# A change to a kernel

A Trainium2 kernel in raw Bass. Each change is traced through the code before it is run; then its result is given, and at the end why.

## The inputs

From the reference program:

~~~python
kernel_name = 'mk_gnn_resnorm_d4_gnn_r8_2c6a7d'
~~~

The reference program's inputs, by name, type and shape:

~~~text
x: float32 [12500, 32]
src: int32 [400000]
dst: int32 [400000]
edge_attr_2: float32 [400000, 2]
edge_attr_3: float32 [400000, 3]
edge_attr_5: float32 [400000, 5]
edge_weight: float32 [400000]
edge_weight1: float32 [400000, 1]
L0_gnn_W: float32 [6, 8, 8]
L1_gnn_weight: float32 [4, 4, 32, 32]
L2_gnn_g: float32 [32, 96]
L2_gnn_mu: float32 [3, 2]
L2_gnn_sigma: float32 [3, 2]
L2_gnn_root: float32 [32, 32]
L2_gnn_bias: float32 [32]
L3_gnn_w1: float32 [1, 64]
L3_gnn_b1: float32 [64]
L3_gnn_w2: float32 [64, 384]
L3_gnn_b2: float32 [384]
~~~

## The kernel

This version passes the check below. Parts that the changes do not touch are left out, as marked.

~~~python
import concourse.bass as bass
from concourse import mybir
from contextlib import ExitStack
import math
F32 = mybir.dt.float32
I32 = mybir.dt.int32
U32 = mybir.dt.uint32
BF16 = mybir.dt.bfloat16
ALU = mybir.AluOpType
ACT = mybir.ActivationFunctionType
AX = mybir.AxisListType
N, E = 12500, 400000
P = 128
TP = E // P
NP, NJ = 125, 100
T = 25
BODY = 5
IT = TP // (T * BODY)
# ... lines 19 to 21 left out
C6 = 0.40824830532073975
# ... lines 23 to 30 stand in the diff
Y1C = math.sqrt(3.0 / (4.0 * math.pi))
# ... lines 32 to 37 left out
BEFORE2 = {0: (4, 1), 1: (3, 1), 2: (0, 0), 3: (1, 0), 4: (2, 0)}
def nth3(i, k):
    return i * (1 if k == 2 else 2) + k // 3 + 1
def nth4(i, k):
    return i + 1 + k // 4
def nth2(i, k):
    return 2 * i + k // 2 + 1
class Count:
    def __init__(self, h):
        self.h, self.n, self.i, self.per, self.first = h, 0, None, 0, 0
    def up(self, by=1):
        self.n += by
        return self.h
# ... lines 51 to 53 left out
        self.i, self.per, self.first = i, per, self.n
    def leave(self, times):
        assert self.n - self.first == self.per, (self.n - self.first, self.per)
        self.n, self.i = self.first + times * self.per, None
def gnn_kernel(nc, x, src, dst, ea2, ea3, ea5, ew, ew1, W0, W1, G2, MU, SG, ROOT, BIAS, w1, b1, w2, b2, out):
    ctx = ExitStack()
    with ctx:
        ctx.enter_context(nc.allow_non_contiguous_dma(reason="small strided loads of weights and block heads"))
        def sb(name, shape, dt=F32):
            return ctx.enter_context(nc.sbuf_tensor("s_" + name, shape, dt))
        def dram(name, shape, dt=F32):
            return nc.dram_tensor("d_" + name, shape, dt, kind="Internal").ap()
        sems = {}
        def sem(name):
            if name not in sems:
                sems[name] = ctx.enter_context(nc.semaphore("m_" + name))
            return sems[name]
        scan_d = dram("scan", [E, 32])
        T0_d = dram("t0", [N, 128])
        X1_d = dram("x1", [N, 32])
        inj_d = dram("inj", [E + N, 32])
# ... lines 75 to 81 stand in the diff
        mask = sb("mask", [P, TP])
# ... lines 83 to 91 stand in the diff
        cnt = sb("cnt", [P, NJ])
        rc = sb("rc", [P, NJ])
        mean = sb("mean", [P, NJ])
        var = sb("var", [P, NJ])
        sd = sb("sd", [P, NJ])
        ident = sb("ident", [P, P])
# ... lines 98 to 114 left out
        ARENA = 34700
        arena = sb("arena", [P, ARENA])
        class Carve:
            def __init__(self, at=0):
                self.at = at
            def __call__(self, n, dt=F32):
                o = self.at
                self.at += n
                assert self.at <= ARENA, self.at
                v = arena[:, o:o + n]
                return v if dt == F32 else v.bitcast(dt)
        psall = ctx.enter_context(nc.psum_tensor("psall", [P, 4096], F32))
        ps = [psall[:, 512 * i:512 * i + 512] for i in range(8)]
        dv = Count(sem("dv"))
# ... lines 129 to 131 left out
        idle2 = sem("idle2")
        mk = {}
        barriers = {}
        def barrier(e, name):
            n = barriers[name] = barriers.get(name, 0) + 1
            e.drain().then_inc(sem("bar"), 1)
            e.wait_ge(sem("bar"), 5 * n)
            e.sem_inc(idle2 if name == "sync" else idle, 1)
# ... lines 140 to 142 left out
        src_v = src.rearrange("(p t) -> p t", p=P)
        dst_v = dst.rearrange("(p t) -> p t", p=P)
        dblk = dst.rearrange("(a b) -> a b", a=NB)
        r3 = lambda a: a[0:NP, :].rearrange("p (j c) -> p j c", c=32)
        bj = lambda a: a[0:NP, :].unsqueeze(2).to_broadcast([NP, NJ, 32])
        C5 = NB // P
        cv = Carve()
# ... lines 150 to 159 left out
        for layer in (0, 2):
# ... lines 161 to 163 left out
        cv = Carve()
# ... lines 165 to 177 left out
        iop = ps[7][:, 256:381]
        iob = iop.unsqueeze(1).to_broadcast([P, 5, 125])
        R5s = psall[:, 0:640].rearrange("p (s b) -> p s b", s=5)[:, :, 0:125]
# ... lines 181 to 193 stand in the diff
        class Spread:
            pass
        S1 = Spread()
        S1.inj = [cv(32 * T) for _ in range(4)]
        S1.at = [cv(2 * T) for _ in range(4)]
        S1.si = [cv(32 * (T + 1)) for _ in range(2)]
        S1.so = [cv(32 * (T + 1)) for _ in range(2)]
        S1.siv = [a.rearrange("p (f t) -> p f t", f=32) for a in S1.si]
        S1.sov = [a.rearrange("p (f t) -> p f t", f=32) for a in S1.so]
# ... lines 203 to 208 left out
        S1.adr = [cv(T, U32) for _ in range(4)]
        S1.pq, S1.pi, S1.pa = cv(T), cv(T, I32), cv(T)
        S1.wt, S1.wl = cv(128), cv(128)
        assert cv.at <= TOP
        S1.tv = ps[7][:, 0:4 * T]
        S1.cen = ps[7][:, 200:204]
# ... lines 215 to 220 stand in the diff
        for layer in range(3):
# ... lines 222 to 234 stand in the diff
            L.mr = psall[:, 2048:2048 + 32 * (T + 1)]
            L.row = [cv(32 * T) for _ in range(2)]
            L.siv = [a.rearrange("p (f t) -> p f t", f=32) for a in L.si]
# ... lines 238 to 245 stand in the diff
                o = L.poff
                L.poff += T * n
                assert L.poff <= 512, L.poff
                return ps[6][:, o:o + T * n].rearrange("p (t c) -> p t c", t=T)
            def tmp(n, L=L):
                o = L.off
                L.off += T * n
                assert L.off <= L.sm.shape[1], L.off
                return L.sm[:, o:o + T * n].rearrange("p (t c) -> p t c", t=T)
            if layer == 2:
                L.YS = [cv(T * 9) for _ in range(3)]
# ... lines 257 to 265 stand in the diff
                L.dirs = [cv(T * 3) for _ in range(3)]
        cv = Carve()
        L3 = Layer()
        L3.gb = [cv(T * 32).rearrange("p (t c) -> p t c", t=T) for _ in range(4)]
        L3.idx = [cv(T, U32) for _ in range(4)]
        L3.fr = [cv(T * 9) for _ in range(2)]
        L3.HS = [cv(P * T) for _ in range(2)]
        L3.ds = [cv(P * T) for _ in range(2)]
        L3.sif, L3.sof, L3.mrf = ([cv(32 * (T + 1)) for _ in range(2)] for _ in range(3))
        L3.si, L3.so, L3.mr = ([a.rearrange("p (f t) -> p f t", f=32) for a in b] for b in (L3.sif, L3.sof, L3.mrf))
        L3.sit = [a[:, :, 1:T + 1].rearrange("p f t -> p t f") for a in L3.si]
        L3.row = [cv(32 * T) for _ in range(2)]
# ... lines 278 to 289 left out
        def tt(i, k):
            return i * (T * BODY) + k * T
        def after(e):
            e.wait_ge(dv.h, dv.now())
# ... lines 294 to 420 left out
        def vector_split_src(e):
# ... lines 422 to 425 left out
            e.tensor_scalar(ntrib, tri[:, :], -1.0, 1.0, ALU.mult, ALU.add).then_inc(dv.up(), 1)
# ... lines 427 to 435 stand in the diff
            e.tensor_copy(hb_.rearrange("p (s b) -> p s b", s=5), R5s).then_inc(dv.up(), 1)
            after(e)
            e.tensor_reduce(tot, hv.rearrange("p s b -> p b s"), AX.X, ALU.add).then_inc(dv.up(), 1)
# ... lines 439 to 453 left out
            for f in range(5):
# ... lines 455 to 457 left out
                e.tensor_copy(hv[:, f], bst).then_inc(dv.up(), 1)
                after(e)
                e.tensor_copy(bst, tot).then_inc(dv.up(), 1)
            mk["starts"] = dv.n
            e.wait_ge(sem("po_tid"), 1)
            e.tensor_copy(tid[0:NP], tid_i[0:NP]).then_inc(dv.up(), 1)
# ... lines 464 to 491 stand in the diff
        def v1(c, name):
            return c * PER1 + (mk["base1"] + ST[name])
        def vector_chunk1(e, c, i, k):
            s4, s2 = k % 4, k % 2
            n0 = dv.n
            def up(ins, name=None):
                ins.then_inc(dv.up(), 1)
                if name:
                    ST[name] = dv.n - n0
            def prev():
# ... lines 502 to 511 left out
            def row(q):
# ... lines 513 to 573 left out
        def vector_spread(e):
            e.memset(S1.mrv[:, :, 0:1], 0.0).then_inc(dv.up(), 1)
            e.tensor_copy(S1.cen, cst[:, 0:4]).then_inc(dv.up(), 1)
            for a in range(2):
                e.memset(S1.so[a], 0.0).then_inc(dv.up(), 1)
# ... lines 579 to 581 left out
            with e.Fori(0, 31) as i:
# ... lines 583 to 588 stand in the diff
                    xr[0:NP, 0:NJ * 32].rearrange("p (j c) -> p j c", c=32), xs[0:NP, :].rearrange("p (j c) -> p j c", c=32),
                    biasg[0:NP, :].unsqueeze(1).to_broadcast([NP, NJ, 32]), ALU.add).then_inc(dv.up(), 1)
# ... lines 591 to 598 left out
        def vector_layer0(e, L, i, k):
            s, s2 = k % 3, k % 2
# ... lines 601 to 642 left out
            mk[0, "g", k] = dv.n
# ... lines 644 to 657 stand in the diff
            a3 = L.dirs[s].rearrange("p (t d) -> p t d", d=3)
            n_ = Y[:, :, 0]
            SQ, n2, sg, rs, rxy, sx, fa, fb = L.SQ, L.n2, L.sg, L.rs, L.rxy, L.sx, L.fa, L.fb
            e.wait_ge(sem(f"dr2_{s}"), nth3(i, k) * 16)
# ... lines 662 to 695 left out
        def vector_layer2(e, L, i, k):
            s, s2 = k % 3, k % 2
# ... lines 698 to 728 left out
        def vector_chunk3(e, c, i, k):
            begin, ends = not isinstance(i, str), i is not None
            i_ = 0 if i is None else i
            s4, s2, p2 = k % 4, k % 2, (k - 1) % 2
            up = lambda ins: ins.then_inc(dv.up(), 1)
            prev = lambda n: e.wait_ge(dv.h, v3(c, n))
# ... lines 735 to 820 left out
        def vector_edges3(e):
# ... lines 822 to 830 left out
            assert dv.n == v3(1, 0), (dv.n, v3(1, 0))
            with e.Fori(0, 31) as i:
                for k in range(1, 5):
                    vector_chunk3(e, i * 4 + k, i, k)
                    vector_groups3(e, i * 4 + k)
# ... lines 836 to 871 stand in the diff
                so_ = L3.so[0] if layer == 3 else layers[layer].sov[(BODY - 1) % 2]
                e.tensor_copy(tails[:, :].unsqueeze(2), so_[:, :, T:T + 1]).then_inc(dv.up(), 1)
                mk[layer, "tails"] = dv.n
                e.memset(agg[0:NP, :], 0.0).then_inc(dv.up(), 1)
                e.wait_ge(sem(f"pe_tail{layer}"), 1)
                e.wait_ge(sem(f"frow{layer}"), 16)
                e.tensor_tensor(frow[:, :], frow[:, :], ps[7][:, 0:32], ALU.add).then_inc(dv.up(), 1)
# ... lines 879 to 881 left out
            else:
# ... lines 883 to 890 stand in the diff
            else:
                e.tensor_tensor(xs[0:NP, :], xs[0:NP, :], agg[0:NP, :], ALU.add).then_inc(dv.up(), 1)
            after(e)
            e.tensor_reduce(mean[0:NP, :], r3(xs), AX.X, ALU.add).then_inc(dv.up(), 1)
            after(e)
            e.tensor_scalar(mean[0:NP, :], mean[0:NP, :], 1.0 / 32, None, ALU.mult).then_inc(dv.up(), 1)
# ... lines 897 to 910 left out
        def vector_program(e):
# ... lines 912 to 918 left out
            vector_edges(e, 0)
            vector_ends_of(e, 0)
# ... lines 921 to 927 stand in the diff
            barrier(e, "vector")
            vector_edges(e, 2)
# ... lines 930 to 964 left out
        def scalar_chunk1(e, c, i, k):
            i_ = 0 if i is None else i
            s4, s2 = k % 4, k % 2
# ... lines 968 to 984 left out
        def scalar_spread(e):
            e.sem_inc(sem("p1_b"), 2)
            e.sem_inc(sem("p1_si"), 4)
            e.sem_inc(sem("p1_x"), 1)
            barrier(e, "scalar")
            e.wait_ge(sem("ld_wt1"), 64)
            e.activation(S1.wt.rearrange("p (o a) -> p o a", a=4), S1.wl.rearrange("p (a o) -> p o a", a=4), ACT.Copy).then_inc(sem("p1_w"), 1)
            scalar_chunk1(e, 0, None, 0)
# ... lines 993 to 1004 stand in the diff
            e.activation(L.n2, L.n2, ACT.Sqrt).then_inc(sem("ac_n2"), 1)
            e.wait_ge(dv.h, i * per + mk[2, "gs", k])
            e.activation(L.GSP, L.GS, ACT.Exp, scale=-0.5).then_inc(sem("ac_gs"), 1)
        def scalar_hidden3(e, i, k, c):
            s2 = k % 2
            e.wait_ge(sem(f"ds3_{s2}"), nth2(i, k) * 16)
            e.wait_ge(sem("pe_r"), c * 25 + 25)
            e.activation(L3.HS[s2][0:64], L3.ds[s2][0:64], ACT.Relu, scale=w1c[:, 0:1], bias=w1c[:, 1:2]).then_inc(sem("ac_h"), 1)
        def scalar_frames3(e, i, k):
            s2 = k % 2
            e.wait_ge(sem(f"fr3_{s2}"), nth2(i, k) * 16)
            e.activation(ps[7][:, 225 * s2:225 * s2 + 225], L3.fr[s2], ACT.Copy).then_inc(sem("ac_M"), 1)
        def scalar_chunk3(e, c, i, k):
            i_ = 0 if i is None else i
# ... lines 1019 to 1052 left out
            e.wait_ge(sem("rowd3_1"), 16 * (62 + 1))
# ... lines 1054 to 1084 stand in the diff
            e.activation(sd[0:NP, :], var[0:NP, :], ACT.Sqrt).then_inc(sem(f"sd{layer}"), 1)
        def scalar_program(e):
# ... lines 1087 to 1092 left out
            scalar_ends_of(e, 0)
# ... lines 1094 to 1100 stand in the diff
            barrier(e, "scalar")
# ... lines 1102 to 1177 left out
        def tensor_spread(e):
# ... lines 1179 to 1183 left out
            with e.Fori(0, 31) as i:
                for k in range(1, 5):
                    tensor_chunk1(e, i * 4 + k, k)
        def tensor_layer0(e, L, i, k):
# ... lines 1188 to 1204 stand in the diff
            for g, (t0, n) in enumerate(GROUPS):
                e.wait_ge(dv.h, v3(c - 1, v3_mul(8)) if g == 8 else v3(c, v3_mul(g - 2)) if g > 1 else v3(c - 1, v3_mul(g + 6)))
                for t in range(n):
                    e.matmul(ps[BANK[g] + t][:, 0:384], hv_[:, :, t0 + t], w2r[:, :], start=True, stop=True).then_inc(sem("pe_r"), 1)
        def tensor_edges3(e):
            e.sem_inc(sem("pe_r"), 50)
            barrier(e, "tensor")
            tensor_chunk3(e, 0, 0)
            with e.Fori(0, 31) as i:
                for k in range(1, 5):
                    tensor_chunk3(e, i * 4 + k, k)
        def tensor_edges(e, layer):
# ... lines 1217 to 1230 stand in the diff
                e.wait_ge(dv.h, mk[layer, "tails"])
                e.matmul(ps[7][:, 0:32], mfix[:, :], tails[:, :], start=True, stop=True).then_inc(sem(f"pe_tail{layer}"), 1)
            if layer == 0:
                tensor_starts(e)
        def tensor_program(e):
# ... lines 1236 to 1241 left out
            tensor_ends_of(e, 0)
# ... lines 1243 to 1249 stand in the diff
            barrier(e, "tensor")
# ... lines 1251 to 1256 left out
        def gpsimd_setup(e):
# ... lines 1258 to 1263 left out
            e.affine_select(out=ident[:, :], in_=ident[:, :], compare_op=ALU.not_equal, fill=1.0,
                            base=0, pattern=[[-1, P]], channel_multiplier=1).then_inc(sem("po_setup"), 1)
            e.affine_select(out=tri[:, :], in_=ones[:, :], compare_op=ALU.is_gt, fill=0.0,
                            base=0, pattern=[[1, P]], channel_multiplier=-1).then_inc(sem("po_setup"), 2)
# ... lines 1268 to 1304 left out
        def gpsimd_edges3(e):
            barrier(e, "gpsimd")
            gpsimd_chunk3(e, 0, 0, 0)
            with e.Fori(0, 31) as i:
                for k in range(1, 5):
                    gpsimd_chunk3(e, i * 4 + k, i, k)
# ... lines 1311 to 1318 stand in the diff
                    b_, ago = BEFORE3[k]
                    e.wait_ge(sem(f"ix{layer}_{s}"), nth3(i, k) * 16)
                    held(e)
                    e.wait_ge(dv.h, (i - ago) * mk[layer, "per"] + mk[layer, "g", b_])
                    held(e)
                    for t in range(T):
                        e.indirect_dma_start(
                            L.gb[s][:, t * L.CW:(t + 1) * L.CW], None, L.tab,
                            bass.IndirectOffsetOnAxis(ap=L.idx[s][:, t:t + 1], axis=0)).then_inc(sem(f"g{layer}_{s}"), 16)
# ... lines 1328 to 1334 stand in the diff
                e.indirect_dma_start(scan_d, bass.IndirectOffsetOnAxis(ap=fe[:, 0:1], axis=0), frow[:, :], None).then_inc(sem(f"frow{layer}"), 16)
# ... lines 1336 to 1345 stand in the diff
                    e.indirect_dma_start(
                        inj_d, bass.IndirectOffsetOnAxis(ap=begi[0:NP, j:j + 1], axis=0), xs[0:NP, 32 * j:32 * j + 32], None).then_inc(sem("injs"), 16)
                e.wait_ge(sem("st_x1"), 16)
                e.indirect_dma_start(frow[:, :], None, X1_d, bass.IndirectOffsetOnAxis(ap=d0i[:, :].bitcast(U32), axis=0)).then_inc(sem("ld_d0"), 16)
        def gpsimd_program(e):
# ... lines 1351 to 1355 left out
            gpsimd_edges(e, 0)
            gpsimd_ends_of(e, 0)
# ... lines 1358 to 1364 stand in the diff
            gpsimd_edges(e, 2)
# ... lines 1366 to 1377 left out
        def sync_table(e, layer):
# ... lines 1379 to 1395 left out
            tab, w = (T0_d, 512) if layer == 0 else (T2_d, 384)
# ... lines 1397 to 1416 left out
        def sync_spread(e):
# ... lines 1418 to 1421 left out
            with e.Fori(0, 31) as i:
# ... lines 1423 to 1428 stand in the diff
            e.sem_inc(idle2, 1)
            e.dma_start(L3.idx[s].bitcast(I32), src_v[:, bass.ds(c * T, T)]).then_inc(sem(f"ix3_{s}"), 16)
        def sync_attr3(e, c, k):
            s = k % 2
            e.dma_start(L3.fr[s], Y_d[:, bass.ds(c * (T * 9), T * 9)]).then_inc(sem(f"fr3_{s}"), 16)
            e.dma_start(L3.ds[s][0:64], ew_d.rearrange("(o c) -> o c", o=1)[:, bass.ds(c * (P * T), P * T)].to_broadcast([64, P * T])).then_inc(sem(f"ds3_{s}"), 16)
        def sync_edges3(e):
# ... lines 1436 to 1439 left out
            with e.Fori(0, 31) as i:
                for k in range(1, 5):
# ... lines 1442 to 1446 left out
                    e.sem_inc(idle2, 1)
                    sync_attr3(e, c + 1, k + 1)
        def sync_edges(e, layer):
            L = layers[layer]
            barrier(e, "sync")
# ... lines 1452 to 1477 stand in the diff
                        e.sem_inc(idle2, 1)
                        e.dma_start(L.dirs[s], ea3.rearrange("(p t) d -> p (t d)", p=P)[:, bass.ds(tt(i, k) * 3, T * 3)]).then_inc(sem(f"dr2_{s}"), 16)
                    if layer == 2:
                        e.wait_ge(dv.h, i * per + mk[2, "Y", k])
                        e.sem_inc(idle2, 1)
                        e.dma_start(Y_d[:, bass.ds(tt(i, k) * 9, T * 9)], L.YS[s]).then_inc(sem(f"yst{s}"), 16)
            if layer == 0:
                e.wait_ge(sem("fill_p"), 125 * 16)
                e.wait_ge(sem("fill_z"), 125 * 16)
# ... lines 1487 to 1506 stand in the diff
                e.wait_ge(sem("st_t3"), 16)
            if layer == 3:
                e.wait_ge(dv.h, mk[3, "xs"])
                e.dma_start(out.rearrange("(p j) f -> p (j f)", p=NP), xs[0:NP, :]).then_inc(sem("out"), 16)
                e.wait_ge(sem("out"), 16)
        def sync_program(e):
# ... lines 1513 to 1517 left out
            e.dma_start(swi, src_v).then_inc(sem("ld_src"), 16)
            barrier(e, "sync")
            sync_edges(e, 0)
            sync_ends_of(e, 0)
# ... lines 1522 to 1528 stand in the diff
            barrier(e, "sync")
            sync_edges(e, 2)
# ... lines 1531 to 1558 left out
~~~

## The check

Each version is built for the chip and then run in the instruction-level simulator with its race detector on. The run must end, and the outputs must be finite and agree with the reference within bounds. A version can fail by a data race, a semaphore race, a deadlock, NaN or inf, wrong values, a read of memory that it has not written, or a refusal by the build. The simulator fills memory that was never written with NaN and refuses most reads of bytes that still belong to an earlier tile. The race detector takes semaphore waits and drains, with what follows from them, as order. Queue order serves between TensorE's matmuls and transposes, except in the row-tile case below; on another engine it does not order a compute instruction's write after an earlier compute instruction's read, whatever the distance. It also counts as data races, when nothing orders them, two engines on one PSUM bank and 32-partition quadrant, reads included; two matmuls from different row tiles of one tiling mode into one bank and quadrant; and two Pool instructions in which different Q7 cores both read or both write the same 16 partitions, the cores being counted from each operand's start partition. A wait on an engine's compute instruction covers its earlier compute instructions. Most reads of SBUF or PSUM bytes last written under another tensor's name are refused, padding included.

## Change 1, to the kernel above

~~~diff
--- before.py
+++ after.py
@@ -23,8 +23,9 @@
 QA = 0.3162277638912201
 QB = 0.18257418274879456
 QC = 0.3651483654975891
-NT1 = 3250
-IT1 = NT1 // (T * BODY)
+Q1 = 825
+NT1 = 4 * Q1
+NC1 = Q1 // T
 CEN = [-1.0, -0.333333283662796, 0.3333333730697632, 1.0]
 H3C = 2.0 / 3.0
 Y0 = 0.5 / math.sqrt(math.pi)
@@ -75,7 +76,8 @@
         T2_d = dram("t2", [N, 96])
         T3_d = dram("t3", [N, 32])
         pay_d = dram("pay", [P * NT1, 33])
-        til_d = dram("til", [NT1])
+        til_d = dram("til", [NP * 27])
+        fold_d = dram("fold", [P * Q1, NJ])
         Y_d = dram("y", [P, (TP + T) * 9])
         ew_d = dram("ew", [(TP // T + 1) * T * P])
         cle_d = dram("cle", [N + 1])
@@ -83,9 +85,10 @@
         xs = sb("x", [P, NJ * 32])
         agg = sb("agg", [P, NJ * 32])
         ta = sb("ta", [P, NJ * 32])
-        xr = sb("xr", [P, NT1])
+        xr = sb("xr", [P, NJ * 32])
         endi = sb("endi", [P, NJ], U32)
-        endb = sb("endb", [P, NJ], U32)
+        endb = sb("endb", [P, 32], U32)
+        cross = sb("cross", [P, 4])
         begi = sb("begi", [P, NJ], U32)
         d0i = sb("d0i", [P, 1], I32)
         io125 = sb("io125", [P, 125])
@@ -181,13 +184,14 @@
         cv = Carve(4000)
         swa, swi, spos = cv(TP), cv(TP, I32), cv(TP)
         cv = Carve()
-        kc = cv(NT1)
+        kc = cv(Q1)
         hb_ = cv(625)
         tot, tls, cum, bst = cv(125), cv(125), cv(125), cv(125)
-        tid_i, tid = cv(26, I32), cv(26)
-        tilb = cv(26)
+        tid_i, tid = cv(27, I32), cv(27)
+        tilb = cv(27)
+        gof, lst = cv(4), cv(2)
         tli = cv(125, I32)
-        big = cv(26 * 25)[0:NP]
+        big = cv(27 * 25)[0:NP]
         assert cv.at <= TOP
         hv = hb_.rearrange("p (s b) -> p s b", s=5)
         cv = Carve()
@@ -215,6 +219,16 @@
         S1.mr = psall[:, 2048:2048 + 32 * (T + 1)]
         S1.mrv = S1.mr.rearrange("p (f t) -> p f t", f=32)
         QUADS = [(4 * g, 4) for g in range(6)] + [(24, 1)]
+        cv = Carve()
+        F1 = Spread()
+        F1.rows = [cv(4 * 33 * T) for _ in range(2)]
+        F1.rowv = [a.rearrange("p (g t c) -> p g t c", g=4, c=33) for a in F1.rows]
+        F1.OH = [cv(20 * NJ) for _ in range(2)]
+        F1.OHv = [a.rearrange("p (g t n) -> p g t n", g=4, t=5) for a in F1.OH]
+        F1.row = [cv(T * NJ) for _ in range(2)]
+        F1.ms = [cv(T) for _ in range(2)]
+        F1.tail = [cv(NJ * 32) for _ in range(3)]
+        assert cv.at <= ARENA
         class Layer:
             pass
         layers = []
@@ -222,13 +236,13 @@
             L = Layer()
             layers.append(L)
             cv = Carve()
-            L.CW = {0: 128, 1: 0, 2: 96}[layer]
-            L.tab = {0: T0_d, 1: None, 2: T2_d}[layer]
+            if layer == 1:
+                continue
+            L.CW = {0: 128, 2: 96}[layer]
+            L.tab = {0: T0_d, 2: T2_d}[layer]
             L.gb = [cv(T * L.CW) for _ in range(3)]
             L.idx = [cv(T, U32) for _ in range(3)]
-            L.AW = {0: 9, 1: 33, 2: 2}[layer]
-            L.np_, L.tp_ = (NJ, NT1) if layer == 1 else (P, TP)
-            L.msk = xr if layer == 1 else mask
+            L.AW = {0: 9, 2: 2}[layer]
             L.at = [cv(T * L.AW) for _ in range(3)]
             L.si = [cv(32 * (T + 1)) for _ in range(2)]
             L.so = [cv(32 * (T + 1)) for _ in range(2)]
@@ -238,8 +252,8 @@
             L.sov = [a.rearrange("p (f t) -> p f t", f=32) for a in L.so]
             L.mrv = L.mr.rearrange("p (f t) -> p f t", f=32)
             L.sit = [a[:, :, 1:T + 1].rearrange("p f t -> p t f") for a in L.siv]
-            L.work = cv({0: 7 * T * 24 + T * 32, 1: 0, 2: T * 96}[layer])
-            L.sm = cv({0: 600, 1: 0, 2: 550}[layer])
+            L.work = cv({0: 7 * T * 24 + T * 32, 2: T * 96}[layer])
+            L.sm = cv({0: 600, 2: 550}[layer])
             L.off = 0
             L.poff = 0
             def ptmp(n, L=L):
@@ -257,9 +271,6 @@
             if layer == 0:
                 L.s1x, L.sn, L.Q, L.a0, L.bm = ptmp(5), ptmp(3), ptmp(9), ptmp(1), tmp(1)
                 assert cv.at <= TOP, cv.at
-            elif layer == 1:
-                L.rows = [a.rearrange("p (t c) -> p t c", c=33) for a in L.at]
-                L.OH = [cv(T * NJ) for _ in range(2)]
             elif layer == 2:
                 L.DF, L.GS, L.GSP, L.SQ, L.n2 = tmp(6), tmp(3), ptmp(3), tmp(3), tmp(1)
                 L.sg, L.rs, L.rxy, L.sx, L.fa, L.fb = tmp(1), tmp(1), tmp(2), tmp(1), tmp(2), tmp(2)
@@ -427,9 +438,9 @@
             e.memset(oneb, 1.0).then_inc(dv.up(), 1)
             e.memset(zr, 0.0).then_inc(dv.up(), 1)
             e.tensor_copy(iop, io125[:, :]).then_inc(dv.up(), 1)
-            e.memset(agg[:, 0:1658], 0.0).then_inc(dv.up(), 1)
-            after(e)
-            e.memset(agg[:, 0:858].rearrange("p (t c) -> p t c", c=33)[:, :, 32:33], -1.0).then_inc(dv.up(), 1)
+            e.memset(agg[:, 0:1724], 0.0).then_inc(dv.up(), 1)
+            after(e)
+            e.memset(agg[:, 0:924].rearrange("p (t c) -> p t c", c=33)[:, :, 32:33], -1.0).then_inc(dv.up(), 1)
         def onehot(e, n, sl):
             return e.tensor_tensor(O[sl], h5[:, :, bass.ds(n, 1)].to_broadcast([P, 5, 125]), iob, ALU.is_equal)
         def vector_starts(e):
@@ -464,28 +475,37 @@
             for b in range(0, 125, 25):
                 after(e)
                 e.tensor_tensor(
-                    big.rearrange("p (t b) -> p t b", t=26), cum[0:NP, b:b + 25].unsqueeze(1).to_broadcast([NP, 26, 25]),
-                    tid[0:NP].unsqueeze(2).to_broadcast([NP, 26, 25]), ALU.is_le).then_inc(dv.up(), 1)
+                    big.rearrange("p (t b) -> p t b", t=27), cum[0:NP, b:b + 25].unsqueeze(1).to_broadcast([NP, 27, 25]),
+                    tid[0:NP].unsqueeze(2).to_broadcast([NP, 27, 25]), ALU.is_le).then_inc(dv.up(), 1)
                 after(e)
-                e.tensor_reduce(bst[0:NP, 0:26], big.rearrange("p (t b) -> p t b", t=26), AX.X, ALU.add).then_inc(dv.up(), 1)
+                e.tensor_reduce(bst[0:NP, 0:27], big.rearrange("p (t b) -> p t b", t=27), AX.X, ALU.add).then_inc(dv.up(), 1)
                 after(e)
                 if b == 0:
-                    e.tensor_copy(tilb[0:NP], bst[0:NP, 0:26]).then_inc(dv.up(), 1)
+                    e.tensor_copy(tilb[0:NP], bst[0:NP, 0:27]).then_inc(dv.up(), 1)
                 else:
-                    e.tensor_tensor(tilb[0:NP], tilb[0:NP], bst[0:NP, 0:26], ALU.add).then_inc(dv.up(), 1)
+                    e.tensor_tensor(tilb[0:NP], tilb[0:NP], bst[0:NP, 0:27], ALU.add).then_inc(dv.up(), 1)
             mk["til"] = dv.n
             e.wait_ge(sem("pe_til"), 2)
-            e.tensor_scalar(mean[0:NP, 0:1], ps[6][0:NP, 1:2], 0.0, float(5 * E), ALU.is_equal, ALU.mult).then_inc(dv.up(), 1)
-            after(e)
-            e.tensor_tensor(mean[0:NP, 0:1], ps[6][0:NP, 0:1], mean[0:NP, 0:1], ALU.add).then_inc(dv.up(), 1)
-            after(e)
-            e.tensor_scalar(mean[0:NP, 0:1], mean[0:NP, 0:1], -1.0, None, ALU.add).then_inc(dv.up(), 1)
-            after(e)
-            e.tensor_scalar(var[0:NP, :], io125[0:NP, 0:NJ], float(NT1), mean[0:NP, 0:1], ALU.mult, ALU.add).then_inc(dv.up(), 1)
-            after(e)
-            e.tensor_copy(endb[0:NP, :], var[0:NP, :]).then_inc(dv.up(), 1)
-            e.wait_ge(sem("ld_kc"), 16)
-            e.tensor_tensor(xr[:, 1:NT1], kc[:, 1:NT1], kc[:, 0:NT1 - 1], ALU.is_equal).then_inc(dv.up(), 1)
+            e.tensor_scalar(lst[0:NP, 0:1], ps[6][0:NP, 0:1], -1.0, None, ALU.add).then_inc(dv.up(), 1)
+            e.tensor_scalar(lst[0:NP, 1:2], ps[6][0:NP, 1:2], 0.0, float(5 * E), ALU.is_equal, ALU.mult).then_inc(dv.up(), 1)
+            e.tensor_scalar(gof[0:NP, 3:4], ps[6][0:NP, 1:2], -1.0, ps[6][0:NP, 0:1], ALU.mult, ALU.add).then_inc(dv.up(), 1)
+            after(e)
+            for r in range(3):
+                e.tensor_scalar(gof[0:NP, r:r + 1], lst[0:NP, 0:1], float(Q1 * (r + 1)), None, ALU.is_ge).then_inc(dv.up(), 1)
+                e.tensor_scalar(cross[0:NP, r:r + 1], gof[0:NP, 3:4], float(Q1 * (r + 1) - 1), None, ALU.is_le).then_inc(dv.up(), 1)
+            after(e)
+            e.tensor_tensor(cross[0:NP, 0:3], cross[0:NP, 0:3], gof[0:NP, 0:3], ALU.mult).then_inc(dv.up(), 1)
+            e.tensor_reduce(mean[0:NP, 0:1], gof[0:NP, 0:3], AX.X, ALU.add).then_inc(dv.up(), 1)
+            after(e)
+            e.scalar_tensor_tensor(out=lst[0:NP, 0:1], in0=mean[0:NP, 0:1], scalar=float(31 * Q1), in1=lst[0:NP, 0:1], op0=ALU.mult, op1=ALU.add).then_inc(dv.up(), 1)
+            after(e)
+            e.tensor_tensor(lst[0:NP, 0:1], lst[0:NP, 0:1], lst[0:NP, 1:2], ALU.add).then_inc(dv.up(), 1)
+            after(e)
+            e.tensor_scalar(var[0:NP, 0:32], io125[0:NP, 0:32], float(Q1), lst[0:NP, 0:1], ALU.mult, ALU.add).then_inc(dv.up(), 1)
+            after(e)
+            e.tensor_copy(endb[0:NP, :], var[0:NP, 0:32]).then_inc(dv.up(), 1)
+            e.wait_ge(sem("ld_kc"), 16 * 4)
+            e.tensor_tensor(xr[:, 1:Q1], kc[:, 1:Q1], kc[:, 0:Q1 - 1], ALU.is_equal).then_inc(dv.up(), 1)
             e.memset(xr[:, 0:1], 0.0).then_inc(dv.up(), 1)
         PER1 = 41
         ST = {}
@@ -583,6 +603,51 @@
                 for k in range(1, 5):
                     vector_chunk1(e, i * 4 + k, i, k)
             dv.n = mk["base1"] + 125 * PER1
+        PER2 = 30
+        def v2_rows(c, b):
+            return c * PER2 + (mk["base2"] + 6 * b + 1)
+        def v2_sum(c, b):
+            return c * PER2 + (mk["base2"] + 6 * b + 12)
+        def vector_rows2(e, i, k, b):
+            s2 = k % 2
+            if b == 0:
+                e.wait_ge(sem(f"ro1_{s2}"), nth2(i, k) * 16)
+            e.tensor_tensor(F1.OHv[(k + b) % 2], F1.rowv[s2][:, :, 5 * b:5 * b + 5, 32:33].to_broadcast([P, 4, 5, NJ]),
+                            iop[:, 0:NJ].unsqueeze(1).unsqueeze(1).to_broadcast([P, 4, 5, NJ]), ALU.is_equal).then_inc(dv.up(), 1)
+        def vector_sums2(e, c, i, k, b):
+            s2 = k % 2
+            e.wait_ge(sem("q_y"), c * 5 + (b + 11))
+            if b == 0:
+                e.wait_ge(sem("q_m"), c + 1)
+                e.wait_ge(sem(f"rowd1_{s2}"), nth2(i, k) * 16)
+            for j in range(5):
+                t = 5 * b + j
+                so_far = F1.row[s2][:, NJ * t - NJ:NJ * t] if t else F1.row[1 - s2][:, NJ * T - NJ:NJ * T]
+                e.wait_ge(dv.h, v2_sum(c, b) - (5 - j) if j else v2_sum(c, b) - 6)
+                e.scalar_tensor_tensor(out=F1.row[s2][:, NJ * t:NJ * t + NJ], in0=so_far, scalar=F1.ms[s2][:, t:t + 1],
+                                       in1=ps[(k + b) % 2][:, NJ * j:NJ * j + NJ], op0=ALU.mult, op1=ALU.add).then_inc(dv.up(), 1)
+        def vector_chunk2(e, c, i, k):
+            i_ = 0 if i is None else i
+            vector_rows2(e, i_, k, 0)
+            if i is None:
+                e.wait_ge(dv.h, v2_rows(0, 0))
+                e.sem_inc(dv.up(5), 5)
+            else:
+                vector_sums2(e, c - 1, i, k - 1, 4)
+            for b in range(4):
+                vector_rows2(e, i_, k, b + 1)
+                vector_sums2(e, c, i_, k, b)
+        def vector_fold(e):
+            for a in range(2):
+                e.memset(F1.row[a], 0.0).then_inc(dv.up(), 1)
+            barrier(e, "vector")
+            mk["base2"] = dv.n
+            vector_chunk2(e, 0, None, 0)
+            with e.Fori(0, NC1 // 4) as i:
+                for k in range(1, 5):
+                    vector_chunk2(e, i * 4 + k, i, k)
+            vector_sums2(e, NC1 - 1, NC1 // 4 - 1, 4, 4)
+            dv.n = v2_sum(NC1 - 1, 4)
         def vector_table2(e):
             for j in range(1):
                 e.tensor_tensor(
@@ -644,14 +709,6 @@
             after(e)
             e.tensor_reduce(S[:, :, 8:32], w7.rearrange("p m t c -> p t c m"), AX.X, ALU.add).then_inc(dv.up(), 1)
             e.tensor_reduce(S[:, :, 0:8], w4, AX.X, ALU.add).then_inc(dv.up(), 1)
-        def vector_layer1(e, L, i, k):
-            s, s2 = k % 3, k % 2
-            b_, ago = BEFORE2[k]
-            ohv = L.OH[s2].rearrange("p (t c) -> p t c", t=T)
-            e.wait_ge(sem(f"ro1_{s}"), nth3(i, k) * 16)
-            e.wait_ge(sem("pe_S"), ((i - ago) * 5 + b_ + 1) * 2 + 10)
-            e.tensor_tensor(ohv, L.rows[s][:, :, 32:33].to_broadcast([P, T, NJ]), iop[:, 0:NJ].unsqueeze(1).to_broadcast([P, T, NJ]), ALU.is_equal).then_inc(dv.up(), 1)
-            mk[1, "g", k] = dv.n
         def vector_directions(e, L, i, k):
             s = k % 3
             Y = L.YS[s].rearrange("p (t c j) -> p t c j", t=T, c=3)
@@ -836,36 +893,30 @@
             dv.n = v3(125, 0)
             vector_chunk3(e, 125, "end", 125)
             assert dv.n == v3(125, 13)
-        vector_body = [vector_layer0, vector_layer1, vector_layer2]
-        DV_CHUNK = {0: 27, 1: 1, 2: 25}
+        vector_body = {0: vector_layer0, 2: vector_layer2}
+        DV_CHUNK = {0: 27, 2: 25}
         def vector_edges(e, layer):
             L = layers[layer]
             e.memset(L.mrv[:, :, 0:1], 0.0).then_inc(dv.up(), 1)
-            if layer == 1:
-                e.tensor_copy(iop, io125[:, :]).then_inc(dv.up(), 1)
             for a in (0, 1):
                 e.memset(L.so[a], 0.0).then_inc(dv.up(), 1)
             barrier(e, "vector")
             per = mk[layer, "per"] = 5 * (DV_CHUNK[layer] + 2)
-            its = IT1 if layer == 1 else IT
-            np_ = L.np_
-            with e.Fori(0, its) as i:
+            with e.Fori(0, IT) as i:
                 dv.enter(i, per)
                 for k in range(BODY):
                     s2 = k % 2
                     vector_body[layer](e, L, i, k)
                     prev = L.sov[(k - 1) % 2] if k else L.sov[(BODY - 1) % 2]
                     after(e)
-                    e.tensor_copy(L.siv[s2][0:np_, :, 0:1], prev[0:np_, :, T:T + 1]).then_inc(dv.up(), 1)
+                    e.tensor_copy(L.siv[s2][:, :, 0:1], prev[:, :, T:T + 1]).then_inc(dv.up(), 1)
                     after(e)
                     b_, ago = BEFORE2[k]
                     e.wait_ge(sem(f"am{layer}"), i * 5 + k + 1)
                     e.wait_ge(sem(f"rowc{layer}"), (i - ago) * 5 + b_ + 3)
-                    if layer == 1:
-                        e.wait_ge(sem("ac_S"), (i * 5 + k + 1) * 2 + 10)
-                    e.tensor_tensor_scan(L.so[s2][0:np_], L.mr[0:np_], L.si[s2][0:np_], 0.0, ALU.mult, ALU.add).then_inc(dv.up(), 1)
+                    e.tensor_tensor_scan(L.so[s2], L.mr, L.si[s2], 0.0, ALU.mult, ALU.add).then_inc(dv.up(), 1)
                     mk[layer, "scan", k] = dv.n
-            dv.leave(its)
+            dv.leave(IT)
         def vector_ends_of(e, layer):
             barrier(e, "vector")
             if layer != 1:
@@ -883,8 +934,15 @@
                 e.memset(agg[0:NP, :], 0.0).then_inc(dv.up(), 1)
                 mk[layer, "frow"] = dv.n
             after(e)
-            e.wait_ge(sem(f"ng{layer}"), 16 * NJ)
-            if layer == 2:
+            e.wait_ge(sem(f"ng{layer}"), 16 * (32 if layer == 1 else NJ))
+            if layer == 1:
+                for r in range(3):
+                    e.wait_ge(sem("ld_tail"), 16 * 3)
+                    after(e)
+                    e.scalar_tensor_tensor(out=agg[0:NP, :], in0=F1.tail[r][0:NP], scalar=cross[0:NP, r:r + 1], in1=agg[0:NP, :], op0=ALU.mult, op1=ALU.add).then_inc(dv.up(), 1)
+                after(e)
+                e.tensor_tensor(r3(xs), r3(xs), agg[0:NP, :].rearrange("p (c j) -> p j c", c=32), ALU.add).then_inc(dv.up(), 1)
+            elif layer == 2:
                 e.tensor_tensor(r3(agg), r3(agg), bj(rc), ALU.mult).then_inc(dv.up(), 1)
                 after(e)
                 e.tensor_tensor(xs[0:NP, :], agg[0:NP, :], xr[0:NP, 0:NJ * 32], ALU.add).then_inc(dv.up(), 1)
@@ -921,7 +979,7 @@
             barrier(e, "vector")
             vector_spread(e)
             barrier(e, "vector")
-            vector_edges(e, 1)
+            vector_fold(e)
             vector_ends_of(e, 1)
             barrier(e, "vector")
             vector_table2(e)
@@ -993,12 +1051,28 @@
             with e.Fori(0, 31) as i:
                 for k in range(1, 5):
                     scalar_chunk1(e, i * 4 + k, i, k)
-        def scalar_layer1(e, L, i, k):
+        def scalar_chunk2(e, c, i, k):
             s2 = k % 2
-            for h_, (ta_, tb_) in enumerate(((0, 16), (16, 25))):
-                bk = 2 * s2 + h_
-                e.wait_ge(sem("pe_S"), (i * 5 + k) * 2 + h_ + 11)
-                e.activation(L.sit[s2][0:NJ, ta_:tb_, :], ps[bk][0:NJ, 0:32 * (tb_ - ta_)].rearrange("p (t c) -> p t c", c=32), ACT.Copy).then_inc(sem("ac_S"), 1)
+            e.wait_ge(dv.h, v2_sum(c - 2, 4))
+            e.activation(F1.ms[s2], xr[:, bass.ds(c * T, T)], ACT.Copy).then_inc(sem("q_m"), 1)
+            if i is not None:
+                scalar_store2(e, c - 1, k - 1)
+        def scalar_store2(e, c, k):
+            e.wait_ge(dv.h, v2_sum(c, 4))
+            e.sem_inc(idle2, 1)
+            e.dma_start(fold_d.rearrange("(p t) n -> p (t n)", p=P)[:, bass.ds(c * (T * NJ), T * NJ)] if not isinstance(c, int) else
+                        fold_d.rearrange("(p t) n -> p (t n)", p=P)[:, c * (T * NJ):(c + 1) * (T * NJ)], F1.row[k % 2]).then_inc(sem(f"rowd1_{k % 2}"), 16)
+        def scalar_fold(e):
+            for a in range(2):
+                e.sem_inc(sem(f"rowd1_{a}"), 16)
+            barrier(e, "scalar")
+            scalar_chunk2(e, 0, None, 0)
+            with e.Fori(0, NC1 // 4) as i:
+                for k in range(1, 5):
+                    scalar_chunk2(e, i * 4 + k, i, k)
+            scalar_store2(e, NC1 - 1, NC1 - 1)
+            e.wait_ge(sem("rowd1_0"), 16 * (NC1 // 2 + 2))
+            e.wait_ge(sem("rowd1_1"), 16 * (NC1 // 2 + 1))
         def scalar_layer2(e, L, i, k):
             per = mk[2, "per"]
             e.wait_ge(dv.h, i * per + mk[2, "n2", k])
@@ -1054,31 +1128,25 @@
         def scalar_edges(e, layer):
             L = layers[layer]
             barrier(e, "scalar")
-            its = IT1 if layer == 1 else IT
-            np_ = L.np_
             per = mk[layer, "per"]
             e.sem_inc(sem(f"rowc{layer}"), 2)
             for k in range(2):
                 e.sem_inc(sem(f"rowd{layer}_{k}"), 16)
-            if layer == 1:
-                e.sem_inc(sem("ac_S"), 10)
-            with e.Fori(0, its) as i:
+            with e.Fori(0, IT) as i:
                 for k in range(BODY):
                     s2 = k % 2
                     e.wait_ge(dv.h, i * per + mk[layer, "scan", k - 1] if k else (i - 1) * per + mk[layer, "scan", BODY - 1])
-                    e.activation(L.mrv[:, :, 1:T + 1], L.msk[:, bass.ds(tt(i, k), T)].unsqueeze(1).to_broadcast([P, 32, T]), ACT.Copy).then_inc(sem(f"am{layer}"), 1)
-                    if layer == 1:
-                        scalar_layer1(e, L, i, k)
-                    elif layer == 2:
+                    e.activation(L.mrv[:, :, 1:T + 1], mask[:, bass.ds(tt(i, k), T)].unsqueeze(1).to_broadcast([P, 32, T]), ACT.Copy).then_inc(sem(f"am{layer}"), 1)
+                    if layer == 2:
                         scalar_layer2(e, L, i, k)
                     e.wait_ge(dv.h, i * per + mk[layer, "scan", k])
                     e.wait_ge(sem(f"rowd{layer}_{s2}"), (i * (3 - s2) + k // 2 + 1) * 16)
-                    e.activation(L.row[s2][0:np_].rearrange("p (t f) -> p t f", t=T), L.sov[s2][0:np_, :, 1:T + 1].rearrange("p f t -> p t f"), ACT.Copy).then_inc(sem(f"rowc{layer}"), 1)
+                    e.activation(L.row[s2].rearrange("p (t f) -> p t f", t=T), L.sov[s2][:, :, 1:T + 1].rearrange("p f t -> p t f"), ACT.Copy).then_inc(sem(f"rowc{layer}"), 1)
                     e.wait_ge(sem(f"rowc{layer}"), i * 5 + k + 3)
                     e.dma_start(
-                        scan_d[0:np_ * L.tp_, :].rearrange("(p t) f -> p (t f)", p=np_)[:, bass.ds(tt(i, k) * 32, T * 32)], L.row[s2][0:np_]).then_inc(sem(f"rowd{layer}_{s2}"), 16)
+                        scan_d.rearrange("(p t) f -> p (t f)", p=P)[:, bass.ds(tt(i, k) * 32, T * 32)], L.row[s2]).then_inc(sem(f"rowd{layer}_{s2}"), 16)
             for s2 in range(2):
-                e.wait_ge(sem(f"rowd{layer}_{s2}"), (its * (3 - s2) + 1) * 16)
+                e.wait_ge(sem(f"rowd{layer}_{s2}"), (IT * (3 - s2) + 1) * 16)
         def scalar_ends_of(e, layer):
             barrier(e, "scalar")
             e.wait_ge(dv.h, mk[layer, "var"])
@@ -1094,7 +1162,7 @@
             barrier(e, "scalar")
             scalar_spread(e)
             barrier(e, "scalar")
-            scalar_edges(e, 1)
+            scalar_fold(e)
             scalar_ends_of(e, 1)
             barrier(e, "scalar")
             scalar_table(e, 2)
@@ -1188,17 +1256,22 @@
             for q in range(5):
                 e.wait_ge(dv.h, i * mk[0, "per"] + mk[0, "oh", k, q])
                 both(e, oneb, O[q], False).then_inc(sem("cnt_pe"), 1)
-        def tensor_layer1(e, L, i, k):
+        def tensor_chunk2(e, c, k):
             s2 = k % 2
-            ohv = L.OH[s2].rearrange("p (t c) -> p t c", t=T)
-            e.wait_ge(dv.h, i * mk[1, "per"] + mk[1, "g", k])
-            for h_, (ta_, tb_) in enumerate(((0, 16), (16, 25))):
-                bk = 2 * s2 + h_
-                b_, ago = BEFORE2[k]
-                e.wait_ge(sem("ac_S"), ((i - ago) * 5 + b_) * 2 + h_ + 1 + 10)
-                for t in range(ta_, tb_):
-                    m = e.matmul(ps[bk][0:NJ, 32 * (t - ta_):32 * (t - ta_) + 32], ohv[:, t], L.rows[k % 3][:, t, 0:32], start=True, stop=True)
-                m.then_inc(sem("pe_S"), 1)
+            for b in range(5):
+                e.wait_ge(dv.h, v2_rows(c, b))
+                for j in range(5):
+                    for g in range(4):
+                        m = e.matmul(ps[(k + b) % 2][32 * g:32 * g + 32, NJ * j:NJ * j + NJ], F1.rowv[s2][:, g, 5 * b + j, 0:32],
+                                     F1.OHv[(k + b) % 2][:, g, j], start=True, stop=True)
+                m.then_inc(sem("q_y"), 1)
+        def tensor_fold(e):
+            e.sem_inc(sem("q_y"), 10)
+            barrier(e, "tensor")
+            tensor_chunk2(e, 0, 0)
+            with e.Fori(0, NC1 // 4) as i:
+                for k in range(1, 5):
+                    tensor_chunk2(e, i * 4 + k, k)
         def tensor_chunk3(e, c, k):
             e.wait_ge(sem("ac_h"), c + 1)
             hv_ = L3.HS[k % 2][0:65].rearrange("h (p t) -> h p t", p=P)
@@ -1217,14 +1290,11 @@
             L = layers[layer]
             if layer == 0:
                 both(e, ones[0:1, :], zr[0:1].rearrange("p (a b) -> p a b", a=5)[:, :, 0:125], True).then_inc(sem("cnt_pe"), 5)
-            if layer == 1:
-                e.sem_inc(sem("pe_S"), 10)
             barrier(e, "tensor")
-            body = {0: tensor_layer0, 1: tensor_layer1}
-            if layer in body:
-                with e.Fori(0, IT1 if layer == 1 else IT) as i:
+            if layer == 0:
+                with e.Fori(0, IT) as i:
                     for k in range(BODY):
-                        body[layer](e, L, i, k)
+                        tensor_layer0(e, L, i, k)
         def tensor_ends_of(e, layer):
             barrier(e, "tensor")
             if layer != 1:
@@ -1243,7 +1313,7 @@
             barrier(e, "tensor")
             tensor_spread(e)
             barrier(e, "tensor")
-            tensor_edges(e, 1)
+            tensor_fold(e)
             tensor_ends_of(e, 1)
             barrier(e, "tensor")
             tensor_table(e, 2)
@@ -1311,8 +1381,6 @@
         def gpsimd_edges(e, layer):
             L = layers[layer]
             barrier(e, "gpsimd")
-            if layer == 1:
-                return
             with e.Fori(0, IT) as i:
                 for k in range(BODY):
                     s = k % 3
@@ -1328,7 +1396,7 @@
         def gpsimd_ends_of(e, layer):
             barrier(e, "gpsimd")
             if layer == 0:
-                e.iota(tid_i, [[1, 26]], base=0, channel_multiplier=26).then_inc(sem("po_tid"), 1)
+                e.iota(tid_i, [[1, 27]], base=0, channel_multiplier=27).then_inc(sem("po_tid"), 1)
             if layer != 1:
                 e.indirect_dma_start(frow[:, :], None, scan_d, bass.IndirectOffsetOnAxis(ap=fe[:, 0:1], axis=0)).then_inc(sem(f"frow{layer}"), 16)
                 e.wait_ge(dv.h, mk[layer, "frow"])
@@ -1336,10 +1404,16 @@
                 e.wait_ge(sem(f"frow{layer}"), 32)
             else:
                 e.wait_ge(dv.h, mk[layer, "frow"])
+            if layer == 1:
+                for f in range(32):
+                    e.indirect_dma_start(
+                        agg[0:NP, NJ * f:NJ * f + NJ], None, fold_d,
+                        bass.IndirectOffsetOnAxis(ap=endb[0:NP, f:f + 1], axis=0), bounds_check=P * Q1 - 1, oob_is_err=False).then_inc(sem("ng1"), 16)
+                return
             for j in range(NJ):
                 e.indirect_dma_start(
                     agg[0:NP, 32 * j:32 * j + 32], None, scan_d,
-                    bass.IndirectOffsetOnAxis(ap=(endb if layer == 1 else endi)[0:NP, j:j + 1], axis=0), bounds_check=E - 1, oob_is_err=False).then_inc(sem(f"ng{layer}"), 16)
+                    bass.IndirectOffsetOnAxis(ap=endi[0:NP, j:j + 1], axis=0), bounds_check=E - 1, oob_is_err=False).then_inc(sem(f"ng{layer}"), 16)
             if layer == 0:
                 e.wait_ge(dv.h, mk[0, "xs"])
                 for j in range(NJ):
@@ -1358,7 +1432,7 @@
             barrier(e, "gpsimd")
             gpsimd_spread(e)
             barrier(e, "gpsimd")
-            gpsimd_edges(e, 1)
+            barrier(e, "gpsimd")
             gpsimd_ends_of(e, 1)
             barrier(e, "gpsimd")
             barrier(e, "gpsimd")
@@ -1423,6 +1497,18 @@
                 for k in range(1, 5):
                     sync_chunk1(e, i * 4 + k, k)
             e.wait_ge(sem("ld_wt1"), 64)
+        def sync_chunk2(e, c, k):
+            s2 = k % 2
+            e.wait_ge(sem("q_y"), c * 5 + 5)
+            e.sem_inc(idle2, 1)
+            e.dma_start(F1.rows[s2].rearrange("p (g w) -> p g w", g=4),
+                        pay_d.rearrange("(p g q) c -> p g (q c)", p=P, g=4)[:, :, bass.ds(c * (33 * T), 33 * T)]).then_inc(sem(f"ro1_{s2}"), 16)
+        def sync_fold(e):
+            barrier(e, "sync")
+            sync_chunk2(e, 0, 0)
+            with e.Fori(0, NC1 // 4) as i:
+                for k in range(1, 5):
+                    sync_chunk2(e, i * 4 + k, k)
         def sync_rows3(e, c, i, k):
             s = k % 4
             e.wait_ge(dv.h, v3(c - 4, MUL))
@@ -1452,26 +1538,19 @@
             if layer == 2:
                 for k in range(3):
                     e.sem_inc(sem(f"yst{k}"), 16)
-            its = IT1 if layer == 1 else IT
-            with e.Fori(0, its) as i:
+            with e.Fori(0, IT) as i:
                 for k in range(BODY):
                     s = k % 3
                     b_, ago = BEFORE3[k]
                     per = mk[layer, "per"]
-                    if layer == 1:
-                        e.wait_ge(sem("pe_S"), ((i - ago) * 5 + b_ + 1) * 2 + 10)
-                    else:
-                        e.wait_ge(dv.h, (i - ago) * per + mk[layer, "g", b_])
+                    e.wait_ge(dv.h, (i - ago) * per + mk[layer, "g", b_])
                     e.sem_inc(idle2, 1)
-                    if layer == 1:
-                        e.dma_start(L.at[s], pay_d.rearrange("(p t) c -> p (t c)", p=P)[:, bass.ds(tt(i, k) * 33, T * 33)]).then_inc(sem(f"ro1_{s}"), 16)
-                    else:
-                        e.dma_start(L.idx[s].bitcast(I32), src_v[:, bass.ds(tt(i, k), T)]).then_inc(sem(f"ix{layer}_{s}"), 16)
+                    e.dma_start(L.idx[s].bitcast(I32), src_v[:, bass.ds(tt(i, k), T)]).then_inc(sem(f"ix{layer}_{s}"), 16)
                     if layer == 0:
                         for o, w_, a_ in ((0, 1, ew1), (1, 3, ea3), (4, 5, ea5)):
                             e.dma_start(L.at[s][:, o * T:(o + w_) * T], a_.rearrange("(p t) d -> p (t d)", p=P)[:, bass.ds(tt(i, k) * w_, T * w_)]).then_inc(sem(f"at0_{s}"), 16)
-                        e.dma_start(pay_d.rearrange("(p t) c -> p (t c)", p=P)[:, bass.ds(i * 4290 + k * 858, 858)], agg[:, 0:858]).then_inc(sem("fill_p"), 16)
-                        e.dma_start(inj_d[0:E, :].rearrange("(p t) f -> p (t f)", p=P)[:, bass.ds(tt(i, k) * 32, 800)], agg[:, 858:1658]).then_inc(sem("fill_z"), 16)
+                        e.dma_start(pay_d.rearrange("(p t) c -> p (t c)", p=P)[:, bass.ds(i * 4356 + k * 858, 924 if k == 4 else 858)], agg[:, 0:924 if k == 4 else 858]).then_inc(sem("fill_p"), 16)
+                        e.dma_start(inj_d[0:E, :].rearrange("(p t) f -> p (t f)", p=P)[:, bass.ds(tt(i, k) * 32, 800)], agg[:, 924:1724]).then_inc(sem("fill_z"), 16)
                     elif layer == 2:
                         e.dma_start(L.at[s], ea2.rearrange("(p t) d -> p (t d)", p=P)[:, bass.ds(tt(i, k) * 2, T * 2)]).then_inc(sem(f"at2_{s}"), 16)
                         e.wait_ge(dv.h, (i - ago) * per + mk[2, "Rn", b_])
@@ -1487,20 +1566,27 @@
             if layer == 2:
                 e.dma_start(Y_d[:, TP * 9:(TP + T) * 9], L.YS[1]).then_inc(sem("yst1"), 16)
                 for k, last in ((0, 3), (1, 4), (2, 2)):
-                    e.wait_ge(sem(f"yst{k}"), nth3(its - 1, last) * 16 + (32 if k == 1 else 16))
+                    e.wait_ge(sem(f"yst{k}"), nth3(IT - 1, last) * 16 + (32 if k == 1 else 16))
         def sync_ends_of(e, layer):
             barrier(e, "sync")
             if layer == 0:
                 e.wait_ge(dv.h, mk["til"])
                 e.dma_start(til_d.rearrange("(p j) -> p j", p=NP), tilb[0:NP]).then_inc(sem("st_til"), 16)
                 e.wait_ge(sem("st_til"), 16)
-                e.dma_start(kc, til_d.rearrange("(o t) -> o t", o=1).to_broadcast([P, NT1])).then_inc(sem("ld_kc"), 16)
+                for g in range(4):
+                    e.dma_start(kc[32 * g:32 * g + 32], til_d[g * Q1:g * Q1 + Q1].rearrange("(o t) -> o t", o=1).to_broadcast([32, Q1])).then_inc(sem("ld_kc"), 16)
+                e.wait_ge(sem("ld_kc"), 16 * 4)
                 e.wait_ge(dv.h, mk[0, "xs"])
                 e.dma_start(X1_d.rearrange("(p j) c -> p (j c)", p=NP), xs[0:NP, :]).then_inc(sem("st_x1"), 16)
                 e.wait_ge(sem("injs"), 16 * NJ)
                 e.wait_ge(sem("ld_d0"), 16)
                 e.dma_start(inj_d[0:E, :].rearrange("(p t) f -> p t f", p=P)[:, 0], frow[:, :]).then_inc(sem("st_d0"), 16)
                 e.wait_ge(sem("st_d0"), 16)
+            if layer == 1:
+                for r in range(3):
+                    e.dma_start(F1.tail[r][0:NP].rearrange("p (f n) -> p f n", f=32),
+                                fold_d.rearrange("(g f t) n -> g f t n", g=4, f=32)[r:r + 1, :, Q1 - 1].to_broadcast([NP, 32, NJ])).then_inc(sem("ld_tail"), 16)
+                e.wait_ge(sem("ld_tail"), 16 * 3)
             if layer == 2:
                 e.wait_ge(dv.h, mk[2, "xs"])
                 e.dma_start(T3_d.rearrange("(p j) c -> p (j c)", p=NP), xs[0:NP, :]).then_inc(sem("st_t3"), 16)
@@ -1522,7 +1608,7 @@
             barrier(e, "sync")
             sync_spread(e)
             barrier(e, "sync")
-            sync_edges(e, 1)
+            sync_fold(e)
             sync_ends_of(e, 1)
             barrier(e, "sync")
             sync_table(e, 2)
~~~

### Trace

1. Hunks in order.
- Constants: Q1=825, NT1=3300, NC1=33.
- DRAM: `til_d` is [3375]; `fold_d` [105600,100] is new.
- SBUF: `xr` is 3200 wide, `endb` 32 wide, `cross` is new.
- Starts carve: `kc` is 825 wide, tid/tilb are 27 wide, `gof` and `lst` are new.
- `F1` carve: rows, OH, row, ms, tail.
- Layer class: layer 1 is skipped.
- Fill: `agg` is memset to 1724.
- Starts: `lst`, `gof`, `cross`, `endb`, `xr`.
- `vector_fold` with PER2=30, v2_rows, v2_sum; layer 1 bodies and the `iop` refresh are removed.
- Ends of layer 1: 32 gathers, tails, transposed add.
- Scalar, tensor, gpsimd and sync folds: semaphores q_y, q_m, ro1, rowd1, ld_tail; PSUM banks 0, 1 and 7.

2. Fill. Per row, pay holds 3300*33=108900 words. `i*4356 + k*858` with 924 at k=4 gives 3432+924=4356 per trip, and 25 trips give 108900. The -1 stripe is 924/33=28 rows, and the zero block 924:1724 is 800 words, inside the memset. The fill closes exactly.

3. Starts. `til_d` has 125*27=3375 words, which covers 3300. Each quarter g of `kc` reads 825 of them; both sync and Vector wait `16 * 4`, the full count. With last=825g+q, the row of feature f is (32g+f)*825+q = last+31*825g+825f, which is what `float(31 * Q1)` and `float(Q1)` form. Empty blocks add 2000000, past the bound 105599, and stay zero from the memset of `agg`. Can `cross` be set for an empty block? That needs c-1 >= Q and c <= Q-1, which is impossible. Each in-place step follows `after(e)`. A pointer scalar in PSUM does not count as a second PSUM input, as the Trainium skill's PSUM page states, so the `gof` line is legal there.

4. Space. F1 is 2*3300+2*2000+2*2500+2*25+3*3200 = 25250 words, below 34700. Barriers separate it from the earlier carves.

5. Does `iop` survive without its refresh? It lies in bank 7, columns 256:381. The printed spread uses of that bank are `S1.tv` (0:100) and `S1.cen` (200:204). The bodies of the spread chunks are left out, so only the printed lines can be cleared.

6. PE and Vector in the fold. Batch (c,b) writes `ps[(k + b) % 2]`; five steps per chunk and k advancing by one make the banks alternate across chunk edges. The PE waits `v2_rows(c, b)` = base+30c+6b+1. The sums of two batches before end at base+30c+6b, so the bank is free. OH of the same parity is rewritten by row b+1 after the sums of batch b-1, which waited for `q_y` of that batch. The output of each column tile is 32 partitions by 500 columns, inside one bank. Distinct column tiles may share a bank, and no batch accumulates. `iop` reads are in bank 7, which neither PE nor ScalarE uses here. This closes on the `q_y` and `dv` waits.

7. Loads and masks. Sync waits `c * 5 + 5`; with the initial 10, c=2 needs 15, meaning chunk 0's five batches are done, so rows[0] is free. `nth2` gives ro1_0 counts 1, 2, 3 at c=0, 2, 4 and ro1_1 counts 1, 2, 3 at c=1, 3, 5. `ms` is rewritten after `v2_sum(c - 2, 4)`. `rowd1` begins at 16; chunk 2 waits 32, the store of chunk 0. The final waits are 18*16 and 17*16, matching 17 even and 16 odd stores plus one each. These counts agree.

8. The `dv` count, first trips. Relative to base2, chunk 0 does row 0 (1), `e.sem_inc(dv.up(5), 5)` (6), then four times one row and five sums: 30. Row 1 lands at 7 = 6*1+1, and the sums of b=0 at 8..12, so `v2_sum(0,0)`=12 holds. Sum j=0 waits 12-6=6, j=1 waits 12-4=8, the value j=0 leaves. Chunk 1: row 0 at 31, sums (0,4) at 32..36; `v2_sum(0,4)`=24+12=36 agrees. The formula for b=4 counts row 0 of the following chunk.

9. Middle trip, c=16. It starts at 480; row 0 lands at 481, the sums of (15,4) at 482..486. `v2_sum(15,4)`=450+36=486. It agrees, and each j waits for its predecessor.

10. Last trip. The loop runs 8 trips of k=1..4, so c=32 is last. It starts at 960, adds 30 and leaves `dv` at 990. Its row 4 was issued inside it, with the sums of b=3. Then comes `vector_sums2(e, NC1 - 1, NC1 // 4 - 1, 4, 4)` with no row before it. Here `v2_sum(32,4)` = 960+36 = 996. Is the missing row 33 replaced by any increment?

11. No line between the loop and that call adds to `dv`. Sum j=0 waits 996-6=990, which is met, and `q_y` at 175 = 10+165, also met. It issues and raises `dv` to 991. Sum j=1 waits `v2_sum(c, b) - (5 - j)` = 996-4 = 992. Only Vector raises `dv` in the printed fold, and it is itself held at this wait with 991. Nothing can supply the missing one.

12. Could base2 be one lower than the real counter? `mk["base2"] = dv.n` follows the two memsets, each with `dv.up()`, and the counter was set from `mk["base1"] + 125 * PER1` before. The assumption that the spread's count is exact rests partly on left-out lines, but the same count serves the waits of the passing code.

13. Other engines. ScalarE's `scalar_store2(e, NC1 - 1, NC1 - 1)` waits 996 and is held too. PE, sync and Pool go on to the next barrier, which needs five arrivals.

14. The remaining places. The tail load reads row Q1-1 of each quarter, [1,32,100] broadcast to 125 partitions; the stores are waited for before the barrier. The feature-major add through `"p (c j) -> p j c"` matches the gathers. Barrier counts match: each fold has one, and Pool's bare `barrier(e, "gpsimd")` stands in for the removed edges.

15. Weighing. No race or illegal operand was found before the end of the fold; the unseen spread lines over `iop` are a minor risk to values only. The off-by-one in the drain of the pipeline is met on every schedule: `dv` stops at 991 while Vector waits for 992. The forecast is a hang at the last five sums of the fold.

Verdict before the run: it deadlocks (chance of passing: 3 in 100).

### Result

The version deadlocked.

~~~text
DeadlockException: Deadlock detected!
simulate(): machine quiescent with 9 timeline(s) still parked — deadlock:
  Core 0: DVE waits for an instruction of its own.
  The program has branches, so an instruction said to be still to come may never run.
  Core 0: DVE is stuck at I-3095 (TensorScalarPtr, kernel.py:627): m_dv (Sem100) is 10103 and must be >= 10104. DVE I-3095 (TensorScalarPtr, kernel.py:627) would add 1, but DVE is stuck at it; 539 more instructions would add to it.
  Core 0: ACT is stuck at I-5645 (EventSemaphore, just before kernel.py:1063): m_dv (Sem100) is 10103 and must be >= 10108. DVE I-3095 (TensorScalarPtr, kernel.py:627) would add 1, but DVE is stuck at it; 539 more instructions would add to it.
  Core 0: SP is stuck at I-12796 (EventSemaphore, just before kernel.py:1587): m_bar (Sem109) is 48 and must be >= 50. PL I-10823 (Drain, just after kernel.py:1409) would add 1, but comes 65 instructions after I-10725, where PL is stuck; 41 more instructions would add to it.
  Core 0: PE is stuck at I-8219 (EventSemaphore, just before kernel.py:1192): m_bar (Sem109) is 48 and must be >= 50. PL I-10823 (Drain, just after kernel.py:1409) would add 1, but comes 65 instructions after I-10725, where PL is stuck; 41 more instructions would add to it.
  Core 0: PL is stuck at I-10725 (EventSemaphore, just before kernel.py:1409): m_bar (Sem109) is 48
~~~

## Trying a fix

Steps 10 and 11 found this fault. DVE's `m_dv` 10103, wanted 10104, is step 11's 991 and 992, so base2 is 9112; ACT's 10108 is step 13's 996. A repair can supply the missing row's count before the last sums, ordered after 990.

~~~diff
--- before.py
+++ after.py
@@ -647,4 +647,6 @@
                 for k in range(1, 5):
                     vector_chunk2(e, i * 4 + k, i, k)
+            e.wait_ge(dv.h, v2_sum(NC1 - 1, 3))
+            e.sem_inc(dv.up(), 1)
             vector_sums2(e, NC1 - 1, NC1 // 4 - 1, 4, 4)
             dv.n = v2_sum(NC1 - 1, 4)
~~~

`v2_sum(32, 3)` is 990, so the increment to 991 is ordered after all counted sums. Sum j=0 then gives 992, which j=1 awaits, and the last gives 996, which releases ScalarE and equals the assigned `dv.n`. The wait keeps the bare increment from racing. What remains is the end of layer 1, the gathers, tails and transposed add, which the hang kept from running; their counts and indices agree on paper. Chance of passing: 85 in 100.

The patched version passed the check.

The run confirms the cause: with one counted increment in front of the last five sums the fold ends, and the rest of the program passes too. The patch cures the fault. It gives up no overlap, because the first of those sums already waited for the same count of 990. The patched version was not run on a chip.

## Why change 1 failed

The deciding rule is in the code: a wait must not need an increment that only the held instruction itself, or a later one of its engine, gives. Before the change, layer 1 ran in `vector_edges`, where `after(e)` took its waits from the running counter, no work of the loop was left to a call after it, and `dv.leave` asserted the count of a trip. A chip would wait on the same semaphore and hang too (not run).

The trace in hindsight. Steps 10 and 11 decided it, and the run of the patched version bears them out. One slip does not touch the verdict: step 14 has the tail load read row Q1-1 of each quarter, but `for r in range(3)` loads only the first three of the four. The message settles step 12's doubt, which rested partly on left-out spread lines: the shortfall is exactly one. Step 5's doubt over `iop` rested on left-out chunk bodies; the patched version keeps those lines and passes in the simulator, which settles nothing about the chip.

To carry over. When a software-pipelined loop gets a drain call outside it and its waits come from a fixed per-chunk count, recount the semaphore in the drain: each increment the steady schedule assumes, here the next chunk's row, must still be issued or replaced, or the waits of the drain call must be lowered to match.
